# A change to a kernel

A Trainium2 kernel in raw Bass. Each change is traced through the code before it is run; then its result is given, and at the end why.

## The inputs

From the reference program:

~~~python
kernel_name = 'mk_recurrent_d2_jaxref_r8_4f5700'
~~~

The reference program's inputs, by name, type and shape:

~~~text
L0_attn_x: float32 [16, 256, 128]
L0_attn_Wq: float32 [128, 512]
L0_attn_Wk: float32 [128, 512]
L0_attn_Wv: float32 [128, 128]
L0_attn_Wg: float32 [128, 128]
L0_attn_Wgk1: float32 [128, 16]
L0_attn_Wgk2: float32 [16, 512]
L0_attn_bgk2: float32 [512]
L0_attn_Wo: float32 [128, 128]
L0_attn_gnw: float32 [32]
L0_ffn_Wg: float32 [8, 128]
L0_ffn_W1: float32 [8, 512, 128]
L0_ffn_b1: float32 [8, 512]
L0_ffn_Wo: float32 [128, 256]
L0_ffn_bo: float32 [128]
L1_attn_w_qkv: float32 [128, 384]
L1_attn_w_proj: float32 [128, 128]
L1_ffn_router_w: float32 [16, 128]
L1_ffn_router_bias: float32 [16]
L1_ffn_bank_mag: float32 [16, 128, 256]
L1_ffn_bank_freq: float32 [16, 128, 256]
L1_ffn_bank_phase: float32 [16, 256]
L1_ffn_bank_down: float32 [16, 256, 128]
L1_ffn_norm_w: float32 [128]
~~~

## The kernel

This version passes the check below. Parts that the changes do not touch are left out, as marked.

~~~python
import concourse.bass as bass
from concourse import mybir
from contextlib import ExitStack
F32 = mybir.dt.float32
BF16 = mybir.dt.bfloat16
I32 = mybir.dt.int32
ACT = mybir.ActivationFunctionType
ALU = mybir.AluOpType
AX = mybir.AxisListType.X
BLOCKED = "blocked"
NT = 32
NB = 16
NG = 8
E0, E1 = 8, 16
G0, G1 = 18, 20
# ... lines 16 to 21 stand in the diff
class Queues:
    ENG = ("pe", "act", "dve", "pool", "sp")
    def __init__(self, nc, ctx):
        self.sem = {e: ctx.enter_context(nc.semaphore(f"done_{e}")) for e in self.ENG}
        self.q = {e: [] for e in self.ENG}
        self.rings = {}
        self.two = {e: [] for e in self.ENG}
        self.clock = {e: 0.0 for e in self.ENG}
        self.latest = 0.0
        self.nc, self.ctx = nc, ctx
    def _flat(self, waits):
        ws = []
        for w in waits:
            ws += w if isinstance(w, (list, tuple)) else [w]
        for w in ws:
# ... lines 37 to 43 stand in the diff
        return end
    def op(self, e, f, *waits, us=0.2):
        ws = self._flat(waits)
        t = Tok(self.sem[e])
        if e != "pe":
            if len(self.two[e]) == 2:
                w = self.two[e].pop(0)
# ... lines 51 to 57 stand in the diff
        r = self.rings.setdefault(ring, [[], 0])
        if len(r[0]) < n:
            r[0].append([self.ctx.enter_context(self.nc.semaphore(f"dma_{ring}{len(r[0])}")), None])
        slot = r[0][r[1] % n]
        r[1] += 1
        ws = self._flat(([slot[1]] if slot[1] else [],) + waits)
        t = Tok(slot[0], (slot[1].val if slot[1] else 0) + 16, self._time(e, ws, us, more))
        t.used = True
        slot[1] = t
        self.q[e].append((ws, f, t, 16))
# ... lines 68 to 75 left out
    def write(self, e, eng):
        seen = {}
        for ws, f, t, inc in self.q[e]:
# ... lines 79 to 83 left out
            for k, (s, v) in need.items():
                eng.wait_ge(s, v)
# ... lines 86 to 93 left out
        self.t, self.free = t, []
class Buf:
    def __init__(self, ap, free=()):
        self.ap, self.free = ap, list(free)
def build(nc, A, out):
    ctx = ExitStack()
    with ctx:
        Q = Queues(nc, ctx)
        op, dma = Q.op, Q.dma
        words = 53200
        arena = ctx.enter_context(nc.sbuf_tensor("arena", [128, words], F32))
        at = [0]
        def sb(n, dt=F32):
            w = n if dt in (F32, I32) else (n + 1) // 2
            o = at[0]
            at[0] += w
            assert at[0] <= words, at[0]
# ... lines 111 to 120 stand in the diff
            us = max(64, r.free_size()) / 2400 * (4 if r.dtype == F32 else 1)
# ... lines 122 to 134 stand in the diff
            if s2 is None:
                return op(eng, lambda e: e.tensor_scalar(o, a, s1, None, f1), *w, us=cost(eng, o))
            return op(eng, lambda e: e.tensor_scalar(o, a, s1, s2, f1, f2), *w, us=cost(eng, o))
        def stt(o, a, s, b, f1, f2, *w):
            return op("dve", lambda e: e.scalar_tensor_tensor(o, a, s, b, f1, f2), *w, us=cost("dve", o))
        def cp(o, i, *w, eng="dve"):
            return op(eng, lambda e: e.tensor_copy(o, i), *w, us=cost(eng, o))
        def red(o, i, f, *w, negate=None):
# ... lines 143 to 148 stand in the diff
            return op("pool", lambda e: e.memset(o, v), *w, us=cost("pool", o))
        def bc(ap, axis, shape):
            return ap.unsqueeze(axis).to_broadcast(shape)
        def load(o, i, *w, us=0.6, more=2.5):
            return dma("sp", lambda e: e.dma_start(o, i), "ld", 24, *w, us=us, more=more)
# ... lines 154 to 166 left out
        identb = sb(128, BF16)
# ... lines 168 to 170 left out
        negTb = sb(128, BF16)
        half = sb(16)
# ... lines 173 to 181 left out
        ei = [sb(80, I32), sb(80, I32)]
        wts = [[sb(32), sb(32), sb(32)] for _ in range(2)]
        bt = sb(4 * 80)
        pht = sb(2 * 80)
        nscr = Buf(sb(512))
        cbuf = [Buf(sb(1024)) for _ in range(2)]
# ... lines 188 to 198 left out
        bufE, bufR, bufN = Buf(sb(1024)), Buf(sb(1024)), Buf(sb(1024))
        bufP = [Buf(sb(1024)) for _ in range(2)]
        bufQ = [Buf(sb(1024)) for _ in range(2)]
        bufK = [Buf(sb(1024)) for _ in range(2)]
        bufKT, bufAT = Buf(sb(1024)), Buf(sb(1024))
        bufV = [Buf(sb(256)) for _ in range(2)]
        bufS = Buf(sb(384))
        Stmp = sb(128)
        oT = Buf(sb(512))
        gscr = Buf(sb(512))
        X1 = at[0]
        at[0] = X0
        MF = sb(16384, BF16).rearrange("p (z c) -> p z c", z=2)
# ... lines 212 to 222 stand in the diff
        Wo0 = sb(256).rearrange("p (c d) -> p c d", c=2)
        rsc0 = Buf(arena[:, at[0]:at[0] + 3584])
        xsb0 = [Buf(sb(512)) for _ in range(2)]
        thb = [Buf(sb(256)) for _ in range(2)]
        hb = [Buf(sb(1024)) for _ in range(2)]
        yb0 = [Buf(sb(512)) for _ in range(2)]
        stage0 = yb0
        Y1 = at[0]
        at[0] = X1
        bufQs = Buf(sb(1024, BF16).rearrange("p (u c) -> p u c", u=2))
        bufKs = Buf(sb(1024, BF16).rearrange("p (u c) -> p u c", u=2))
# ... lines 234 to 241 stand in the diff
        at[0] = max(Y1, at[0])
        xTb = [Buf(sb(1024, BF16).rearrange("p (z c) -> p z c", z=2)) for _ in range(2)]
        print("words", X0, X1, Y1, at[0])
        xs = [nc.dram_tensor(f"xs{l}", (G * 512, 128), F32).ap() for l, G in enumerate((G0, G1))]
        ys = [nc.dram_tensor(f"ys{l}", (G * 512, 128), F32).ap() for l, G in enumerate((G0, G1))]
        xd = A["x"].rearrange("(t p) d -> p t d", p=128)
        t_x = [load(x[:, 0:4, :], xd[:, 0:4, :])]
        t_cst = load(cst, A["cst"])
        t_x += [load(x[:, 4 * g:4 * g + 4, :], xd[:, 4 * g:4 * g + 4, :]) for g in range(1, NG)]
        t_gk1, t_gk2 = load(Wgk1, A["Wgk1"]), load(Wgk2[0:17, :], A["Wgk2"])
        t_wq, t_wk, t_wvg = load(Wq, A["Wq"]), load(Wk, A["Wk"]), load(Wvg, A["Wvg"])
        t_rw = [load(rw[E0], A["rw0"]), load(rw[E1], A["rw1"])]
        t_wo, t_gnw = load(Wo, A["Wo"]), load(gnw, A["gnw"])
        t_b1 = load(b1e[0:8, :], A["b1"])
        t_half = fill(half, -0.5)
        zero = o_all[:, 24:32, :].rearrange("p t d -> p (t d)")
        t_zero = fill(zero, 0.0)
        t_one = [fill(g1T[b].ap[0:32, :], 1.0) for b in range(2)]
        t_sm = fill(smask, 1.0)
        t_sm = fill(smask.rearrange("p (c i) -> p c i", i=64)[:, :, 0:1], 0.0, t_sm)
        t_idb = cp(identb, ident, t_cst)
        t_trib = cp(trib, tri, t_cst)
# ... lines 264 to 285 stand in the diff
                v = xs[l].rearrange("(p r) d -> p (r d)", p=128)
                n = G * 512
                for o in range(0, n, 1024):
                    m = min(1024, n - o)
                    zt[l].append(dma("sp", lambda e, v=v, o=o, m=m: e.dma_start(v[:, o:o + m], zero[:, 0:m]), "zf", 20, t_zero))
                    yield
        t_wos = ts(Wo, Wo, gnw, 0.5, ALU.mult, ALU.mult, t_wo, t_gnw)
        st = [stats[:, 16 * i:16 * i + 16] for i in range(12)]
        t_n = [[None] * NG, [None] * NG]
        t_xT = [[None] * NG, [None] * NG]
        def norm(l, g, ready, free):
            k = st[g % 4]
            mu, va, rs = k[:, 0:4], k[:, 4:8], k[:, 8:12]
            xg, xo = x[:, 4 * g:4 * g + 4, :], xn[:, 4 * g:4 * g + 4, :]
            sq = nscr.ap.rearrange("p (t d) -> p t d", t=4)
            t = red(mu, xg, ALU.add, ready)
            t = ts(mu, mu, 1.0 / 128, None, ALU.mult, None, t)
            t = tt(xo, xg, bc(mu, 2, [128, 4, 128]), ALU.subtract, t, free)
            yield
            t = act(sq, xo, ACT.Square, t, nscr.free)
            t = red(va, sq, ALU.add, t)
# ... lines 307 to 313 stand in the diff
            b = take("B2")
            for k in range(4):
                t2 = tr(b.t[:, 128 * k:128 * k + 128], xn[:, 4 * g + k, :], ident, t, t_cst, b.free)
            t2 = act(xnT[:, 512 * g:512 * g + 512], b.t[:, :], ACT.Copy, t2, free)
            b.free = [t2]
            t_xT[l][g] = t2
            yield
        res, scat, ydone, tab = {}, {}, {}, {}
        def route(l, E, rs_):
            R = rs_.ap
# ... lines 324 to 364 left out
            N = 64 * E
# ... lines 366 to 454 left out
        s_tok = [[None] * NG, [None] * NG]
        n1, n2 = [0], [0]
        part_of = {}
        def gla1():
            for b in range(NB):
# ... lines 460 to 488 left out
                P, N = bufP[i2], bufN
# ... lines 490 to 527 left out
        def gla2():
            for b in range(NB):
# ... lines 530 to 592 left out
                t_o = act(o_all[:, 2 * b:2 * b + 2, :], k.t[:, 0:256].rearrange("p (u c) -> p u c", u=2), ACT.Copy, t, *zt)
# ... lines 594 to 599 left out
                of = o_all[:, 4 * g:4 * g + 4, :].rearrange("p t d -> p (t d)")
                o8 = of.rearrange("p (a c) -> p a c", c=32)
                gr = gring[g % 2]
                s3 = gscr.ap
                ms = ostats[:, 16 * g:16 * g + 16]
# ... lines 605 to 611 stand in the diff
                te = stt(s3, s3, 1.0, gr.ap, ALU.add, ALU.mult, te)
                t = tt(of, of, s3, ALU.mult, te, t)
                gscr.free = [t]
                gr.free = [te]
                yield
                k = take("A2")
                for c in range(4):
                    t2 = tr(k.t[:, 128 * c:128 * c + 128], o_all[:, 4 * g + c, :], ident, t, k.free)
                t3 = act(oT.ap, k.t[:, :], ACT.Copy, t2, oT.free)
                k.free = [t3]
                yield
                k = take("A2")
                for c in range(4):
                    t2 = mm(k.t[:, 128 * c:128 * c + 128], oT.ap[:, 128 * c:128 * c + 128], Wo, t3, t_wos, k.free)
# ... lines 626 to 630 left out
        up_done = [0, 0]
        h_tok = {}
        def rows(l, g, xsb):
            b = xsb[g % 2]
            src = xs[l][512 * g:512 * g + 512, :].rearrange("(j p) d -> p j d", p=128)
            return dma("sp", lambda e: e.dma_start(b.ap.rearrange("p (j d) -> p j d", j=4), src), "xs", 2, scat[l], b.free)
        def turn(l, g, xsb, ld):
            k = take("B2")
            for j in range(4):
                t = tr(k.t[:, 128 * j:128 * j + 128], xsb[g % 2].ap[:, 128 * j:128 * j + 128], ident, ld, k.free)
            xsb[g % 2].free = [t]
            b = xTb[g % 2]
            t = act(b.ap[:, 0, :], k.t[:, :], ACT.Copy, t, b.free)
            t = tt(b.ap[:, 1, :], k.t[:, :], b.ap[:, 0, :], ALU.subtract, t)
            k.free = [t]
            return t
        def up(l, E, W, g, j, k, *w):
            b = xTb[g % 2]
            c4 = slice(128 * j, 128 * j + 128)
            def f(e):
                v = e.value_load(ei[l][0:1, 4 * g + j:4 * g + j + 1], min_val=0, max_val=E - 1)
                for c in range(4):
                    hi = W[:, 0, bass.DynSlice(v * 512 + 128 * c, 128)]
                    lo = W[:, 1, bass.DynSlice(v * 512 + 128 * c, 128)]
                    o = k.t[:, 128 * c:128 * c + 128]
                    e.matmul(o, hi, b.ap[:, 0, c4], start=True, stop=False, skip_group_check=True)
                    e.matmul(o, hi, b.ap[:, 1, c4], start=False, stop=False, skip_group_check=True)
                    r = e.matmul(o, lo, b.ap[:, 0, c4], start=False, stop=True, skip_group_check=True)
                return r
            return op("pe", f, *w, us=0.9)
        def store(l, g, k, yb, t):
            y = yb[g % 2]
            t = cp(y.ap, k.t[:, :], t, y.free)
            k.free = [t]
            dst = ys[l][512 * g:512 * g + 512, :].rearrange("(j p) d -> p j d", p=128)
            t = dma("sp", lambda e: e.dma_start(dst, y.ap.rearrange("p (j d) -> p j d", j=4)), "ys", 8, t)
            y.free = [t]
            return t
# ... lines 669 to 674 stand in the diff
            ld = {0: rows(0, 0, xsb0), 1: rows(0, 1, xsb0)}
            t_turn = turn(0, 0, xsb0, ld[0])
            yield
            for g in range(G0):
                while up_done[1] < g - 1:
                    yield BLOCKED
                h = hb[g % 2]
                cur = t_turn
                for j in range(4):
                    k = take("B1")
                    t = up(0, E0, W1, g, j, k, cur, tw1, tab[0], k.free)
                    th = thb[j % 2]
                    tile = 4 * g + j
                    for c in range(2):
                        t2 = act(th.ap[:, 128 * c:128 * c + 128], k.t[:, 256 + 128 * c:384 + 128 * c], ACT.Tanh, t, th.free,
                                 scale=0.5, bias=bt[:, 80 * (2 + c) + tile:80 * (2 + c) + tile + 1])
                    t2 = ts(th.ap, th.ap, 1.0, None, ALU.add, None, t2)
                    for c in range(2):
                        t_h = stt(h.ap[:, 256 * j + 128 * c:256 * j + 128 * c + 128], k.t[:, 128 * c:128 * c + 128],
                                  bt[:, 80 * c + tile:80 * c + tile + 1], th.ap[:, 128 * c:128 * c + 128], ALU.add, ALU.mult, t2, h.free)
                    th.free = [t_h]
                    k.free = [t_h]
                    if j == 2 and g + 1 < G0:
                        t_turn = turn(0, g + 1, xsb0, ld[g + 1])
                        if g + 2 < G0:
                            ld[g + 2] = rows(0, g + 2, xsb0)
                    yield
                xTb[g % 2].free = [t]
                h_tok[0, g] = t_h
# ... lines 704 to 709 stand in the diff
                while up_done[0] <= g:
                    yield BLOCKED
                h = hb[g % 2]
                k = take("B2")
                for j in range(4):
                    for c in range(2):
                        t = mm(k.t[:, 128 * j:128 * j + 128], h.ap[:, 256 * j + 128 * c:256 * j + 128 * c + 128], Wo0[:, c, :], h_tok[0, g], t_wo0, k.free,
                               start=(c == 0), stop=(c == 1))
                    if j == 1:
                        yield
                h.free = [t]
                outs.append(store(0, g, k, yb0, t))
                up_done[1] = g + 1
# ... lines 723 to 729 stand in the diff
            for t_ in range(4 * g, 4 * g + 4):
                for k in range(2):
                    got.append(dma("pool", lambda e, t_=t_, k=k: e.indirect_dma_start(
# ... lines 733 to 739 stand in the diff
            yaf, ybf = sc.ap[:, 0:512], sc.ap[:, 512:1024]
            t = tt(ya, ya, bc(w1, 2, sh), ALU.mult, got, t_w[l])
            t1 = tt(yb_, yb_, bc(w2, 2, sh), ALU.mult, t)
            t = tt(yaf, yaf, ybf, ALU.add, t, t1)
            yield
            if l == 0:
                t1 = tt(yb_, bc(ws, 2, sh), bc(bo_b, 1, sh), ALU.mult, t, t_bo, eng="pool")
                t = tt(yaf, yaf, ybf, ALU.add, t, t1)
            else:
                ms = st[4 + g % 4][:, 0:4]
# ... lines 750 to 756 stand in the diff
            t1 = act(ybf, yaf, ACT.Tanh, t, scale=0.5)
            yield
            t = stt(yaf, ybf, 1.0, yaf, ALU.add, ALU.mult, t1)
            xg = x[:, 4 * g:4 * g + 4, :].rearrange("p t d -> p (t d)")
            while s_tok[l][g] is None:
                yield BLOCKED
            t = stt(yaf, yaf, 0.5, s_all[:, 4 * g:4 * g + 4, :].rearrange("p t d -> p (t d)"), ALU.mult, ALU.mult, t, s_tok[l][g])
            t = tt(xg, xg, yaf, ALU.add, t)
            sc.free = [t]
            x_tok[l][g] = t
            yield
        m1, m2 = [0], [0]
# ... lines 769 to 775 stand in the diff
            t3 = [fill(b.ap, 1.0, l0y) for b in bufVe]
            return t1, t2, t3
        def mha1():
            while 0 not in ydone:
                yield BLOCKED
            t_qs0, t_ks0, t_ve = mha_init()
            for b in range(NB):
                while t_xT[1][b // 2] is None or m2[0] < b - 1:
                    yield BLOCKED
                QK = bufQK[b % 2]
                V = bufVe[b % 2]
                for u in range(2):
                    tl = 2 * b + u
# ... lines 789 to 795 left out
                    t1 = act(q[:, :, 0:2, :], bc(pq, 2, sh), ACT.Copy, t, bufQs.free, t_qs0)
                    t2 = act(kk[:, :, :, 0, :], bc(pk, 2, sh), ACT.Copy, t, bufKs.free, t_ks0)
# ... lines 798 to 812 left out
                for u, rnd in ((0, 0), (1, 0), (1, 1)):
                    gs = range(4) if u == 0 else range(2 * rnd, 2 * rnd + 2)
                    w = 128 * (u + 1)
                    for i in range(4):
# ... lines 817 to 821 left out
                        kv = k.t[:, :].rearrange("p (n c) -> p n c", c=w)
# ... lines 823 to 828 left out
                Q2 = bufQ2[b % 2]
                k = take("A1")
                kb = k.t[:, :].bitcast(BF16)
                for u in range(2):
                    for g in range(4):
                        t = tr(kb[:, 256 * g + 128 * u:256 * g + 128 * u + 128], bufQs.ap[:, u, 128 * g:128 * g + 128], identb, tm, k.free)
                t7 = act(Q2.ap, kb.rearrange("p (g q) -> p g q", g=4), ACT.Copy, t, Q2.free)
                k.free = [t7]
                bufQs.free = [t]
                m_of[b] = (t6, t7, t3)
                m1[0] = b + 1
# ... lines 840 to 892 stand in the diff
                yt.free = [t]
                t3 = act(yT.ap, k.t[:, 0:256], ACT.Copy, t, yT.free)
                k.free = [t3]
                yield
                k = take("A2")
                for u in range(2):
                    t = mm(k.t[:, 128 * u:128 * u + 128], yT.ap[:, 128 * u:128 * u + 128], Wproj, t3, t_proj, k.free)
                yT.free = [t]
                t4 = act(s_all[:, 2 * b:2 * b + 2, :].rearrange("p t d -> p (t d)"), k.t[:, 0:256], ACT.Copy, t, x_tok[0][b // 2])
                k.free = [t4]
                if b % 2:
                    s_tok[1][b // 2] = t4
                yield
        tmf, t_dn = [], []
        def weights1():
            while s_tok[0][NG - 1] is None:
# ... lines 909 to 915 stand in the diff
        up1 = [0, 0]
        def ffn1_up():
# ... lines 918 to 995 stand in the diff
            for g in range(NG):
                yield from norm(0, g, [t_x[g]], [])
# ... lines 998 to 1020 stand in the diff
            while live:
                for z in sorted(live, key=lambda z: (z[0], z[1])):
                    Q.latest = 0.0
                    try:
                        r = next(z[2])
                    except StopIteration:
                        live.remove(z)
                        break
                    if r is not BLOCKED:
                        z[0] = max(z[0], Q.latest)
                        break
                else:
                    raise RuntimeError("all streams wait")
        def prelude():
            yield
            late["wo0"] = load(Wo0, A["Wo0"])
            late["bo"] = load(bo_b, A["bo"])
            late["qkv"] = load(Wqkv, A["Wqkv"])
            late["proj"] = load(Wproj, A["Wproj"])
            late["rb"] = load(rb, A["rb"])
# ... lines 1041 to 1054 stand in the diff
        block = ctx.enter_context(nc.Block())
        @block.tensor
        def _(eng):
            Q.write("pe", eng)
        @block.scalar
        def _(eng):
            Q.write("act", eng)
        @block.vector
        def _(eng):
            Q.write("dve", eng)
        @block.gpsimd
        def _(eng):
            Q.write("pool", eng)
        @block.sync
        def _(eng):
# ... lines 1070 to 1117 left out
~~~

## The check

Each version is built for the chip and then run in the instruction-level simulator with its race detector on. The run must end, and the outputs must be finite and agree with the reference within bounds. A version can fail by a data race, a semaphore race, a deadlock, NaN or inf, wrong values, a read of memory that it has not written, or a refusal by the build. The simulator fills memory that was never written with NaN and refuses most reads of bytes that still belong to an earlier tile.

## Change 1, to the kernel above

~~~diff
--- before.py
+++ after.py
@@ -16,6 +16,7 @@
 TWO_PI = 6.2831845
 INV2PI = 0.15915494309189535
 MAGIC = 12582912.0
+TABLES = {ACT.Exp: ("exp", "ln"), ACT.Tanh: ("exp",), ACT.Ln: ("ln",), ACT.Sin: ("sin",)}
 class Tok:
     def __init__(self, sem=None, val=None, at=0.0):
         self.sem, self.val, self.at, self.used = sem, val, at, False
@@ -37,7 +38,7 @@
             w.used = True
         return ws
     def _time(self, e, ws, us, more=0.0):
-        begin = max([self.clock[e]] + [w.at + 0.1 for w in ws])
+        begin = max([self.clock[e]] + [w.at + 0.15 for w in ws])
         self.clock[e] = begin + us
         end = begin + us + more
         self.latest = max(self.latest, end)
@@ -51,7 +52,7 @@
                 w.used = True
                 ws.append(w)
             self.two[e].append(t)
-        t.at = self._time(e, ws, us)
+        t.at = self._time(e, ws, us, 0.1 if e == "pe" else 0.0)
         self.q[e].append((ws, f, t, 1))
         return t
     def dma(self, e, f, ring, n, *waits, us=0.6, more=2.0):
@@ -111,10 +112,11 @@
             v = arena[:, o:o + w]
             return v if dt == F32 else v.bitcast(dt)
         banks = [Bank(ctx.enter_context(nc.psum_tensor(f"bank{i}", [128, 512], F32))) for i in range(8)]
-        rings = {r: [banks[2 * n:2 * n + 2], 0] for n, r in enumerate(("A1", "A2", "B1", "B2"))}
+        rings = {"A1": [banks[0:2], 0], "A2": [banks[2:4], 0], "A3": [banks[4:5], 0],
+                 "B1": [banks[5:7], 0], "B2": [banks[7:8], 0]}
         def take(r):
             s = rings[r]
-            b = s[0][s[1] % 2]
+            b = s[0][s[1] % len(s[0])]
             s[1] += 1
             return b
         def mm(o, l, r, *w, start=True, stop=True):
@@ -122,13 +124,20 @@
             return op("pe", lambda e: e.matmul(o, l, r, start=start, stop=stop, skip_group_check=True), *w, us=us)
         def tr(o, i, ident, *w):
             return op("pe", lambda e: e.transpose(o, i, ident), *w, us=0.055)
+        table = [None]
         def act(o, i, f, *w, scale=1.0, bias=0.0):
-            us = 0.19 + i.free_size() * 0.00083
+            us = 0.08 + i.free_size() * 0.00083
+            have = TABLES.get(f)
+            if have and table[0] not in have:
+                table[0] = have[0]
+                us += 1.28
+            if not isinstance(bias, float):
+                us += 0.09
             if f == ACT.Copy:
                 return op("act", lambda e: e.activation(o, i, f, scale=scale), *w, us=us)
             return op("act", lambda e: e.activation(o, i, f, scale=scale, bias=bias), *w, us=us)
         def cost(eng, a):
-            return 0.1 + a.free_size() * (0.00104 if eng == "dve" else 0.0018)
+            return 0.07 + a.free_size() * (0.00104 if eng == "dve" else 0.002)
         def tt(o, a, b, f, *w, eng="dve"):
             return op(eng, lambda e: e.tensor_tensor(o, a, b, f), *w, us=cost(eng, o))
         def ts(o, a, s1, s2, f1, f2, *w, eng="dve"):
@@ -143,6 +152,8 @@
             if negate:
                 return op("dve", lambda e: e.tensor_reduce(o, i, AX, f, negate=True), *w, us=cost("dve", i))
             return op("dve", lambda e: e.tensor_reduce(o, i, AX, f), *w, us=cost("dve", i))
+        def power(o, i, n, *w):
+            return op("pool", lambda e: e.tensor_tensor(o, i, half[:, 0:n], ALU.pow), *w, t_half, us=0.3 + 0.17 * n)
         def recip(o, i, *w):
             return op("dve", lambda e: e.reciprocal(o, i), *w, us=0.1 + 0.007 * i.free_size())
         def fill(o, v, *w):
@@ -212,11 +223,12 @@
         stage1 = [Buf(sb(1024)) for _ in range(2)]
         rsc1 = Buf(arena[:, at[0]:at[0] + 6144])
         DN = sb(4096)
-        rbuf = Buf(sb(2048))
+        rbuf = [Buf(sb(1024)) for _ in range(2)]
         xsb1 = [Buf(sb(512)) for _ in range(2)]
         yb1 = [Buf(sb(512)) for _ in range(2)]
         xnf = xn.rearrange("p t d -> p (t d)")
-        tb, ub = Buf(xnf[:, 0:2048]), Buf(xnf[:, 2048:4096])
+        tb = [Buf(xnf[:, 1024 * i:1024 * i + 1024]) for i in range(2)]
+        ub = [Buf(xnf[:, 2048 + 1024 * i:3072 + 1024 * i]) for i in range(2)]
         X1 = max(X1, at[0])
         at[0] = X1
         W1 = sb(8192, BF16).rearrange("p (z c) -> p z c", z=2)
@@ -234,8 +246,7 @@
         bufQK = [Buf(sb(2048, BF16).rearrange("p (z g q) -> p z g q", z=2, g=4)) for _ in range(2)]
         bufQ2 = [Buf(sb(1024, BF16).rearrange("p (g q) -> p g q", g=4)) for _ in range(2)]
         bufVe = [Buf(sb(288).rearrange("p (t h c) -> p t h c", t=2, h=16)) for _ in range(2)]
-        PT0 = Buf(sb(4096))
-        PT1 = Buf(sb(2048))
+        PT = [Buf(sb(3072)) for _ in range(2)]
         ry = Buf(sb(32))
         yt = Buf(sb(256))
         yT = Buf(sb(256))
@@ -264,22 +275,22 @@
         t_onb = cp(onesb, ones, t_cst)
         t_ngb = cp(negb, negm_c, t_cst)
         t_ngTb = cp(negTb, negmT_c, t_cst)
-        def split(dst, src, st, tok0, eng, n=1024):
+        def split(dst, src, st, tok0, n=1024):
             done = []
             for c in range(src.shape[1] // n):
                 b = st[c % 2]
                 b_ap = b.ap[:, 0:n]
                 tl = load(b_ap, src[:, n * c:n * c + n], b.free, tok0)
                 hi, lo = dst[:, 0, n * c:n * c + n], dst[:, 1, n * c:n * c + n]
-                t1 = cp(hi, b_ap, tl, eng=eng)
-                t2 = tt(lo, b_ap, hi, ALU.subtract, t1, eng=eng)
+                t1 = act(hi, b_ap, ACT.Copy, tl)
+                t2 = tt(lo, b_ap, hi, ALU.subtract, t1)
                 b.free = [t2]
                 done.append(t2)
                 yield
             return done
         tw1 = []
         def weights0():
-            tw1.extend((yield from split(W1, A["W1"], stage0, [], "pool", 512)))
+            tw1.extend((yield from split(W1, A["W1"], stage0, [], 512)))
         zt = [[], []]
         def zeros():
             for l, G in enumerate((G0, G1)):
@@ -307,7 +318,7 @@
             nscr.free = [t]
             t = ts(va, va, 1.0 / 128, 1e-5, ALU.mult, ALU.add, t)
             yield
-            t = tt(rs, va, half[:, 0:4], ALU.pow, t, t_half, eng="pool")
+            t = power(rs, va, 4, t)
             t = tt(xo, xo, bc(rs, 2, [128, 4, 128]), ALU.mult, t)
             t_n[l][g] = t
             yield
@@ -605,7 +616,7 @@
                 t = act(s3, of, ACT.Square, t_o, gscr.free)
                 t = red(ms, s3.rearrange("p (a c) -> p a c", c=32), ALU.add, t)
                 t = ts(ms, ms, 1.0 / 32, 1e-5, ALU.mult, ALU.add, t)
-                t = tt(ms, ms, half, ALU.pow, t, t_half, eng="pool")
+                t = power(ms, ms, 16, t)
                 te = act(s3, gr.ap, ACT.Tanh, t, t_g, scale=0.5)
                 yield
                 t = tt(o8, o8, bc(ms, 2, [128, 16, 32]), ALU.mult, t)
@@ -669,6 +680,8 @@
         def ffn0_up():
             while 0 not in scat:
                 yield BLOCKED
+            while len(tw1) < 8:
+                yield BLOCKED
             for b in xTb + thb + hb:
                 b.free = b.free + rsc0.free
             xsb0[0].free = xsb0[1].free = rsc0.free
@@ -704,6 +717,8 @@
                 up_done[0] = g + 1
         def ffn0_down():
             outs = []
+            while up_done[0] == 0:
+                yield BLOCKED
             yb0[0].free = yb0[0].free + tw1
             yb0[1].free = yb0[1].free + tw1
             for g in range(G0):
@@ -723,7 +738,8 @@
                 yield
             ydone[0] = outs
         x_tok = [[None] * NG, [None] * NG]
-        def comb(l, g):
+        got_of = {}
+        def fetch(l, g):
             sc = cbuf[g % 2]
             Y = sc.ap.rearrange("p (k t d) -> p k t d", k=2, t=4)
             got = []
@@ -733,7 +749,23 @@
                         Y[:, k, t_ % 4, :], None, ys[l][:, :],
                         bass.IndirectOffsetOnAxis(ap=slot_i[l][:, 32 * k + t_:32 * k + t_ + 1], axis=0)),
                         "ga", 16, ydone[l], sc.free, us=1.05, more=2.5))
-            yield
+            got_of[l, g] = got
+        def fetches(l):
+            while l not in ydone:
+                yield BLOCKED
+            if l == 0:
+                cbuf[0].free = tab[0]
+            for g in range(NG):
+                while g >= 2 and x_tok[l][g - 2] is None:
+                    yield BLOCKED
+                fetch(l, g)
+                yield
+        def comb(l, g):
+            while (l, g) not in got_of:
+                yield BLOCKED
+            sc = cbuf[g % 2]
+            Y = sc.ap.rearrange("p (k t d) -> p k t d", k=2, t=4)
+            got = got_of[l, g]
             sh = [128, 4, 128]
             w1, w2, ws = (w[:, 4 * g:4 * g + 4] for w in wts[l])
             ya, yb_ = Y[:, 0], Y[:, 1]
@@ -750,7 +782,7 @@
                 t1 = act(ybf, yaf, ACT.Square, t)
                 t1 = red(ms, yb_, ALU.add, t1)
                 t1 = ts(ms, ms, 1.0 / 128, 1e-6, ALU.mult, ALU.add, t1)
-                t1 = tt(ms, ms, half[:, 0:4], ALU.pow, t1, eng="pool")
+                t1 = power(ms, ms, 4, t1)
                 yield
                 t = tt(ya, ya, bc(ms, 2, sh), ALU.mult, t, t1)
                 t = tt(ya, ya, bc(nw, 1, sh), ALU.mult, t, t_nw, eng="pool")
@@ -769,7 +801,7 @@
         m_of = {}
         def mha_init():
             l0y = ydone[0]
-            for b in (bufQs, bufKs, *bufQK, *bufQ2, *bufVe, PT0, PT1, ry, yt, yT):
+            for b in (bufQs, bufKs, *bufQK, *bufQ2, *bufVe, *PT, ry, yt, yT):
                 b.free = list(l0y)
             t1 = fill(bufQs.ap, 0.0, l0y)
             t2 = fill(bufKs.ap, 1.0, l0y)
@@ -840,53 +872,55 @@
                 yield
         def mha2():
             sc = 8 ** -0.5
-            P0 = PT0.ap.rearrange("p (g i q) -> p g i q", g=4, i=4)
-            P1 = PT1.ap.rearrange("p (g i q) -> p g i q", g=4, i=4)
             for b in range(NB):
                 while m1[0] <= b:
                     yield BLOCKED
                 t6, t7, t_v = m_of[b]
                 KT, Q2 = bufQK[b % 2].ap[:, 1], bufQ2[b % 2].ap
-                te = []
-                for kt, rnd in ((0, 0), (0, 1), (1, 0)):
-                    gs = range(2 * rnd, 2 * rnd + 2) if kt == 0 else range(4)
-                    w = 256 if kt == 0 else 128
-                    qs = slice(256 - w, 256)
-                    PT, pb = ((P0, PT0), (P1, PT1))[kt]
+                V = bufVe[b % 2]
+                ko = None
+                for r in range(2):
+                    B = PT[r]
+                    P = (B.ap[:, 0:2048].rearrange("p (i g q) -> p i g q", g=2, i=4),
+                         B.ap[:, 2048:3072].rearrange("p (i g q) -> p i g q", g=2, i=4))
+                    te = []
+                    for kt in range(2):
+                        w = 256 - 128 * kt
+                        for i in range(4):
+                            k = take("A2")
+                            p = slice(32 * i, 32 * i + 25)
+                            for n in range(2):
+                                mm(k.t[:, w * n:w * n + w], KT[p, 2 * r + n, 128 * kt:128 * kt + 128], Q2[p, 2 * r + n, 128 * kt:256], t6, t7, k.free,
+                                   start=(n == 0), stop=False)
+                            kv = k.t[:, 0:2 * w].rearrange("p (n c) -> p n c", c=w)
+                            t = mm(kv[:, :, 0:128], identb, bc(negTb, 1, [128, 2, 128]), t_ngTb, start=False)
+                            t2 = act(P[kt][:, i], kv, ACT.Exp, t, B.free, scale=sc)
+                            k.free = [t2]
+                            te.append(t2)
+                            yield
+                    if r == 1:
+                        bufQK[b % 2].free = [t]
+                        bufQ2[b % 2].free = [t]
+                    ko = take("A3")
+                    ov = ko.t[:, 0:144].rearrange("p (u h c) -> p u h c", u=2, h=8)
                     for i in range(4):
-                        k = take("A2")
-                        p = slice(32 * i, 32 * i + 25)
-                        for n, g in enumerate(gs):
-                            mm(k.t[:, w * n:w * n + w], KT[p, g, 128 * kt:128 * kt + 128], Q2[p, g, qs], t6, t7, k.free,
-                               start=(n == 0), stop=False)
-                        kv = k.t[:, :].rearrange("p (n c) -> p n c", c=w)
-                        t = mm(kv[:, :, 0:128], identb, bc(negTb, 1, [128, len(gs), 128]), t_ngTb, start=False)
-                        t2 = act(PT[:, gs[0]:gs[0] + len(gs), i, :], kv, ACT.Exp, t, pb.free, scale=sc)
-                        k.free = [t2]
-                        te.append(t2)
+                        for n in range(2):
+                            h, hl = 8 * r + 4 * n + i, 4 * n + i
+                            mm(ov[:, 0, hl, :], P[0][:, i, n, 0:128], V.ap[:, 0, h, :], te, t_v, ko.free)
+                            mm(ov[:, 1, hl, :], P[0][:, i, n, 128:256], V.ap[:, 0, h, :], start=True, stop=False)
+                            t = mm(ov[:, 1, hl, :], P[1][:, i, n, :], V.ap[:, 1, h, :], start=False, stop=True)
                         yield
-                bufQK[b % 2].free = [t]
-                bufQ2[b % 2].free = [t]
-                V = bufVe[b % 2]
-                k = take("A2")
-                p0 = PT0.ap.rearrange("p (h q) -> p h q", h=16)
-                p1 = PT1.ap.rearrange("p (h q) -> p h q", h=16)
-                ov = k.t[:, 0:288].rearrange("p (u h c) -> p u h c", u=2, h=16)
-                for h in range(16):
-                    mm(ov[:, 0, h, :], p0[:, h, 0:128], V.ap[:, 0, h, :], te, t_v, k.free)
-                    mm(ov[:, 1, h, :], p0[:, h, 128:256], V.ap[:, 0, h, :], start=True, stop=False)
-                    t = mm(ov[:, 1, h, :], p1[:, h, :], V.ap[:, 1, h, :], start=False, stop=True)
-                    if h % 4 == 3:
-                        yield
-                PT0.free, PT1.free, V.free = [t], [t], [t]
-                r3 = ry.ap.rearrange("p (u h) -> p u h", u=2)
-                t1 = recip(r3, ov[:, :, :, 8:9].rearrange("p u h o -> p u (h o)"), t, ry.free)
-                y4 = yt.ap.rearrange("p (u h c) -> p u h c", u=2, h=16)
-                t2 = tt(y4, ov[:, :, :, 0:8], bc(r3, 3, [128, 2, 16, 8]), ALU.mult, t1, yt.free)
+                    B.free = [t]
+                    if r == 1:
+                        V.free = [t]
+                    r3 = ry.ap[:, 16 * r:16 * r + 16].rearrange("p (u h) -> p u h", u=2)
+                    t1 = recip(r3, ov[:, :, :, 8:9].rearrange("p u h o -> p u (h o)"), t, ry.free if r == 0 else [])
+                    y4 = yt.ap.rearrange("p (u h c) -> p u h c", u=2, h=16)[:, :, 8 * r:8 * r + 8, :]
+                    t2 = tt(y4, ov[:, :, :, 0:8], bc(r3, 3, [128, 2, 8, 8]), ALU.mult, t1, yt.free if r == 0 else [])
+                    ko.free = [t2]
+                    yield
                 ry.free = [t2]
-                k.free = [t2]
                 m2[0] = b + 1
-                yield
                 k = take("A2")
                 for u in range(2):
                     t = tr(k.t[:, 128 * u:128 * u + 128], yt.ap[:, 128 * u:128 * u + 128], ident, t2, k.free)
@@ -909,7 +943,7 @@
                 yield BLOCKED
             for b in stage1:
                 b.free = [s_tok[0][NG - 1]]
-            tmf.extend((yield from split(MF, A["MF"], stage1, [s_tok[0][NG - 1]], "pool")))
+            tmf.extend((yield from split(MF, A["MF"], stage1, [s_tok[0][NG - 1]])))
             while 1 not in tab or t_w[1] is None:
                 yield BLOCKED
             t_dn.append(load(DN, A["DN"], rsc1.free))
@@ -918,78 +952,82 @@
             while 1 not in scat or not t_dn:
                 yield BLOCKED
             end0 = [s_tok[0][NG - 1]]
-            tb.free = ub.free = scat[1] + t_xT[1]
-            rbuf.free = rsc1.free
+            for b in tb + ub:
+                b.free = scat[1] + t_xT[1]
+            for b in rbuf:
+                b.free = rsc1.free
             for b in xsb1 + yb1:
                 b.free = rsc1.free + end0
             ld = {0: rows(1, 0, xsb1), 1: rows(1, 1, xsb1)}
             t_turn = turn(1, 0, xsb1, ld[0])
             yield
-            p3 = pht.rearrange("p (c j) -> p j c", c=2)
-            for mg in range(G1 // 2):
-                while up1[1] < mg:
+            for g in range(G1):
+                while up1[1] < g - 1:
                     yield BLOCKED
-                for g in (2 * mg, 2 * mg + 1):
-                    cur = t_turn
-                    for j in range(4):
-                        k = take("B1")
-                        c0 = 1024 * (g % 2) + 256 * j
-                        cs = slice(c0, c0 + 256)
-                        t = up(1, E1, MF, g, j, k, cur, tmf, tab[1], k.free)
-                        t1 = act(tb.ap[:, cs], k.t[:, 0:256], ACT.Tanh, t, tb.free)
-                        t1 = act(ub.ap[:, cs], k.t[:, 256:512], ACT.Abs, t, ub.free)
-                        t1 = act(rbuf.ap[:, cs], k.t[:, 256:512], ACT.Relu, t, rbuf.free, scale=INV2PI)
-                        k.free = [t1]
-                        if j == 2 and g + 1 < G1:
-                            t_turn = turn(1, g + 1, xsb1, ld[g + 1])
-                            if g + 2 < G1:
-                                ld[g + 2] = rows(1, g + 2, xsb1)
-                        yield
-                    xTb[g % 2].free = [t]
-                r4 = rbuf.ap.rearrange("p (j c q) -> p (j c) q", j=8, c=2)
-                pb = p3[:, 8 * mg:8 * mg + 8, :]
-                t_r = None
+                T, U, R = tb[g % 2], ub[g % 2], rbuf[g % 2]
+                cur = t_turn
+                for j in range(4):
+                    k = take("B1")
+                    cs = slice(256 * j, 256 * j + 256)
+                    t = up(1, E1, MF, g, j, k, cur, tmf, tab[1], k.free)
+                    act(T.ap[:, cs], k.t[:, 0:256], ACT.Tanh, t, T.free)
+                    act(U.ap[:, cs], k.t[:, 256:512], ACT.Abs, t, U.free)
+                    t1 = act(R.ap[:, cs], k.t[:, 256:512], ACT.Relu, t, R.free, scale=INV2PI)
+                    k.free = [t1]
+                    if j == 2 and g + 1 < G1:
+                        t_turn = turn(1, g + 1, xsb1, ld[g + 1])
+                        if g + 2 < G1:
+                            ld[g + 2] = rows(1, g + 2, xsb1)
+                    yield
+                xTb[g % 2].free = [t]
+                t_up[g] = t1
+                up1[0] = g + 1
+        t_up = {}
+        def ffn1_mid():
+            for g in range(G1):
+                while up1[0] <= g:
+                    yield BLOCKED
+                T, U, R = tb[g % 2].ap, ub[g % 2].ap, rbuf[g % 2].ap
+                t_r = []
                 for c in range(2):
-                    rc = rbuf.ap.rearrange("p (j c q) -> p j c q", j=8, c=2)[:, :, c, :]
-                    pc = pht[:, 80 * c + 8 * mg:80 * c + 8 * mg + 8]
-                    t_r = tt(rc, rc, bc(pc, 2, [128, 8, 128]), ALU.add, t1, tab[1], eng="pool")
-                t = act(ub.ap, ub.ap, ACT.Exp, t1, scale=-1.0)
-                t = act(ub.ap, ub.ap, ACT.Ln, t, bias=1.0)
-                yield
-                t = stt(rbuf.ap, ub.ap, INV2PI, rbuf.ap, ALU.mult, ALU.add, t, t_r)
-                t = ts(ub.ap, rbuf.ap, MAGIC, None, ALU.add, None, t)
-                t = stt(ub.ap, ub.ap, MAGIC, rbuf.ap, ALU.subtract, ALU.subtract, t)
-                rbuf.free = [t]
-                yield
-                t = act(ub.ap, ub.ap, ACT.Sin, t, scale=-TWO_PI)
-                t_h = tt(tb.ap, tb.ap, ub.ap, ALU.mult, t, eng="pool")
-                ub.free = [t_h]
-                h_tok[1, mg] = t_h
-                up1[0] = mg + 1
+                    rc = R.rearrange("p (j c q) -> p j c q", j=4, c=2)[:, :, c, :]
+                    pc = pht[:, 80 * c + 4 * g:80 * c + 4 * g + 4]
+                    t_r.append(tt(rc, rc, bc(pc, 2, [128, 4, 128]), ALU.add, t_up[g], tab[1], eng="pool"))
+                t = act(U, U, ACT.Exp, t_up[g], scale=-1.0)
+                Q.q["act"].append(([], lambda e: e.preload_act_table_set("natural_log_exp_and_others"), Tok(), 0))
+                t = act(U, U, ACT.Ln, t, bias=1.0)
+                yield
+                t = stt(R, U, INV2PI, R, ALU.mult, ALU.add, t, t_r)
+                t = ts(U, R, MAGIC, None, ALU.add, None, t)
+                t = stt(U, U, MAGIC, R, ALU.subtract, ALU.subtract, t)
+                rbuf[g % 2].free = [t]
+                yield
+                t = act(U, U, ACT.Sin, t, scale=-TWO_PI)
+                t_h = tt(T, T, U, ALU.mult, t, eng="pool")
+                ub[g % 2].free = [t_h]
+                h_tok[1, g] = t_h
                 yield
         def ffn1_down():
             outs = []
-            for mg in range(G1 // 2):
-                while up1[0] <= mg:
+            for g in range(G1):
+                while (1, g) not in h_tok:
                     yield BLOCKED
-                for g in (2 * mg, 2 * mg + 1):
-                    k = take("B2")
-                    for j in range(4):
-                        def down(e, k=k, j=j, g=g):
-                            v = e.value_load(ei[1][0:1, 4 * g + j:4 * g + j + 1], min_val=0, max_val=E1 - 1)
-                            for c in range(2):
-                                h0 = 1024 * (g % 2) + 256 * j + 128 * c
-                                m = e.matmul(k.t[:, 128 * j:128 * j + 128], tb.ap[:, h0:h0 + 128],
-                                             DN[:, bass.DynSlice(v * 256 + 128 * c, 128)], start=(c == 0), stop=(c == 1), skip_group_check=True)
-                            return m
-                        t = op("pe", down, h_tok[1, mg], t_dn, k.free, us=0.5)
-                        if j == 1:
-                            yield
-                    outs.append(store(1, g, k, yb1, t))
-                    if g % 2:
-                        tb.free = [t]
-                        up1[1] = mg + 1
-                    yield
+                k = take("B2")
+                for j in range(4):
+                    def down(e, k=k, j=j, g=g):
+                        v = e.value_load(ei[1][0:1, 4 * g + j:4 * g + j + 1], min_val=0, max_val=E1 - 1)
+                        for c in range(2):
+                            h0 = 256 * j + 128 * c
+                            m = e.matmul(k.t[:, 128 * j:128 * j + 128], tb[g % 2].ap[:, h0:h0 + 128],
+                                         DN[:, bass.DynSlice(v * 256 + 128 * c, 128)], start=(c == 0), stop=(c == 1), skip_group_check=True)
+                        return m
+                    t = op("pe", down, h_tok[1, g], t_dn, k.free, us=0.5)
+                    if j == 1:
+                        yield
+                tb[g % 2].free = [t]
+                outs.append(store(1, g, k, yb1, t))
+                up1[1] = g + 1
+                yield
             ydone[1] = outs
         late = {}
         def first():
@@ -998,23 +1036,23 @@
             yield from route(0, E0, rsc0)
             yield from scatter(0)
         def mid():
-            while 0 not in ydone:
-                yield BLOCKED
-            cbuf[0].free = tab[0]
             for g in range(NG):
-                yield from comb(0, g)
+                while x_tok[0][g] is None:
+                    yield BLOCKED
                 yield from norm(1, g, [x_tok[0][g]], scat[0] + [s_tok[0][g]])
             rsc1.free = [s_tok[0][NG - 1]]
             late["ph"] = load(phe[0:16, :], A["phase"], cbuf[1].free)
             yield from route(1, E1, rsc1)
             cbuf[1].free = tab[1]
             yield from scatter(1)
+        def combs(l, odd):
+            for g in range(odd, NG, 2):
+                yield from comb(l, g)
         def last():
             od = out.rearrange("(t p) d -> p t d", p=128)
-            while 1 not in ydone:
-                yield BLOCKED
             for g in range(NG):
-                yield from comb(1, g)
+                while x_tok[1][g] is None:
+                    yield BLOCKED
                 dma("sp", lambda e, g=g: e.dma_start(od[:, 4 * g:4 * g + 4, :], x[:, 4 * g:4 * g + 4, :]), "out", 8, x_tok[1][g])
         def merge(gens):
             live = [[0.0, n, g] for n, g in enumerate(gens)]
@@ -1041,14 +1079,12 @@
             late["nw"] = load(nw, A["nw"])
         for _ in zeros():
             pass
-        for _ in weights0():
-            pass
         for _ in prelude():
             pass
         t_wo0, t_bo, t_qkv, t_proj, t_rb, t_nw = (late[k] for k in ("wo0", "bo", "qkv", "proj", "rb", "nw"))
         t_wo0 = ts(Wo0, Wo0, 0.5, None, ALU.mult, None, t_wo0, eng="pool")
         rsc0.free = []
-        merge([first(), gla1(), gla2(), ffn0_up(), ffn0_down(), mid(), mha1(), mha2(), weights1(), ffn1_up(), ffn1_down(), last()])
+        merge([first(), weights0(), gla1(), gla2(), ffn0_up(), ffn0_down(), fetches(0), combs(0, 0), combs(0, 1), mid(), mha1(), mha2(), weights1(), ffn1_up(), ffn1_mid(), ffn1_down(), fetches(1), combs(1, 0), combs(1, 1), last()])
         ends = [s[1] for r in Q.rings.values() for s in r[0]]
         Q.q["sp"].append((ends, None, Tok(), 0))
         Q.count()
~~~

### Trace

1. The diff, hunk by hunk.
 - `TABLES`, `_time` 0.1→0.15, PE `more` 0.1, `act`/`cost` figures: the timing model that orders emission.
 - `rings`: A1 banks 0-1, A2 2-3, A3 bank 4, B1 5-6, B2 bank 7 alone; `take` uses `len(s[0])`.
 - `power`: pool `tensor_tensor` pow with `half`, plus `t_half`.
 - `rbuf`, `tb`, `ub` become pairs of 1024 words; `PT0`/`PT1` become two of 3072.
 - `split`: high part on ACT, low part on DVE; `weights0` moves into the merge.
 - `ffn0_up` waits for 8 `tw1`; `ffn0_down` waits for `up_done[0]`.
 - `comb` loses its gathers to `fetch`/`fetches`; `combs` even and odd.
 - `mha2`: two rounds of 8 heads, output in A3.
 - `ffn1_up`/`ffn1_mid`/`ffn1_down`: one group each; an ACT table preload.

2. Space. `rbuf` 2·1024 = 2048, the old figure; `PT` 2·3072 = 6144 = 4096 + 2048; `tb`/`ub` cover `xnf` 0..4095 as before. No growth.

3. `split`. Could a low part be read early? W1 has 8·512 = 4096 columns, so 8 chunks of 512, and `while len(tw1) < 8` holds `ffn0_up` until all are emitted; `up` then waits on `tw1`. `stage0` is `yb0`. `rsc0` spans 3584 words = xsb0 1024 + thb 512 + hb 2048, ending where `yb0` starts. `ffn0_down` appends `tw1` to `yb0` after `up_done[0]` is nonzero, hence after `tw1` is full. Closed.

4. `power`. `half` is 16 wide, n is 4 or 16, all SBUF operands; GpSimd needs no PSUM. `t_half` is now waited for everywhere. Closed.

5. `fetches`. For g = 0, 1 the buffers are `cbuf[0]` (free = `tab[0]`) and `cbuf[1]`. For g = 2, `x_tok[l][0]` must exist, and `comb` sets `sc.free = [t]` just before `x_tok`. For g = 7 the same with 5. `mid` waits for `x_tok[0][7]` before the phase load uses `cbuf[1].free`. Level 1 fetches need `ydone[1]`, far later. Closed by `sc.free`.

6. `mha2`. Head index: h = 8r + 4n + i equals 4g + i with g = 2r + n. `P[0][:, i]` is [128,2,256], like `kv` with w = 256; for kt = 1 it is [128,2,128]. n = 0 has start, which clears the bank's bits; n = 1 overwrites its own columns; the mask matmul adds to both. The Trainium skill's PSUM page describes exactly that clear-and-overwrite. Is A3 held across yields with a second taker? Only `mha2` takes A3, and r = 1 waits on `ko.free = [t2]`. `yt.free` is waited for at r = 0 on DVE, ahead of r = 1 in the same queue. Closed.

7. `ffn1` buffers. Trip g = 0: free lists are `scat[1] + t_xT[1]` and `rsc1.free`. Trip g = 2 needs `up1[1] >= 1`, so down(0) was emitted, hence mid(0): `rbuf[0].free`, `ub[0].free` and `tb[0].free` are set. g = 19 needs down(17). `t_r` now carries both pool adds. The preload stands between Exp and Ln in the ACT queue with increment 0, as the final sp entry has; how `write` treats it lies in omitted lines.

8. Bank B2, now one bank. Who takes it? `norm`, `route` and `turn` take, fill, evacuate and set `free` within one step. `ffn0_down` and `ffn1_down` do not: after `k = take("B2")` there is `if j == 1: yield` with the bank half filled, and `k.free` is replaced only in `store`. Formerly the next `take` gave the other bank of two. Now `s[1] % 1` is always 0: bank 7.
 Can another taker run in that gap? `ffn1_up` at j == 2 calls `turn(1, g + 1, ...)`. Its four `tr` write columns 0..511 of bank 7 and wait only on `k.free`, which still names the previous store's copy. That is satisfied, so nothing stops them.

9. Does the merge actually interleave them? A stream's key becomes `Q.latest`, the end of its last step. Take the middle trip g = 5. `ffn1_mid` emits `t_h`, a pool multiply costing 0.07 + 1024·0.002 ≈ 2.1 µs after a Sin of about 0.9 plus perhaps 1.28 for its table. Down(5) has an older key, so its first half tends to be emitted soon after `h_tok[1, 5]` appears. Its matmuls begin at `t_h.at + 0.15`, so its key goes to about `t_h.at + 1.25`, several µs ahead. Meanwhile `up1[1]` is 5, and `while up1[1] < g - 1` lets up(6) run all four j, with turn(7) at j == 2. Its steps carry keys of roughly PE end plus 1.1 µs. Over 19 turns at least one falling in a gap is very likely, though exact keys depend on omitted streams. `ffn0` has the same pattern with 17 further turns, its first half waiting on `h_tok[0, g]`; there its keys may often finish first.

10. What follows. PE order: down j = 0, 1 write columns 0..255; turn's transposes overwrite 0..511; ACT copies and DVE subtracts; `k.free = [t]`. Down j = 2, 3 pass the new `k.free`, so they wait for the turn's readers and write columns 256..511 with start. `store` copies all 512: columns 0..255 now hold transposed x rows in place of down outputs for tiles j = 0, 1. The TensorE page of the Trainium skill has matmuls start and complete in program order, so the two PE writes are ordered; every read by ACT or DVE is waited for. So no race and no NaN: finite activations take the wrong place, and reach `ys` and then the output. `skip_group_check=True` keeps the matmuls from a group complaint.

11. Could a late transpose wait for a cycle? The half-emitted down waits only on earlier emitted tokens, so no deadlock.

12. Weighing. Buffers, heads, gathers and weights close. The one open fault is bank 7, held over a yield by the down streams while `turn` can take it again. It depends on the emission order, which the modelled times make very likely, and it shows as finite wrong rows. The forecast is wrong values.

Verdict before the run: it gives wrong values (chance of passing: 13 in 100).

### Result

The version passed the check.

## Why change 1 passed

A near version failed with a data race:

~~~text
RaceCondition: Single-core race (core 0)
READ(arena) without proper synchronization with prior op WRITE(arena) which is Activation instruction #622, but this READ is only synchronized with Activation instructions through #621.
Prior Instruction I-19747 : ACT Activation wait:S[done_act]>=620 out=[dt.float32@arena_set+6144:[[53200, 128], [1, 1024]]] in=[dt.float32@arena_set+6144:[[53200, 128], [1, 1024]], 0, -1, 0] func=ActivationFunctionType.Exp  update:S[done_act]++1
[cut]
~~~

From that version to this one:

~~~diff
--- before.py
+++ after.py
@@ -995,5 +995,5 @@
                     t_r.append(tt(rc, rc, bc(pc, 2, [128, 4, 128]), ALU.add, t_up[g], tab[1], eng="pool"))
                 t = act(U, U, ACT.Exp, t_up[g], scale=-1.0)
-                op("act", lambda e: e.preload_act_table_set("natural_log_exp_and_others"), us=0.0)
+                Q.q["act"].append(([], lambda e: e.preload_act_table_set("natural_log_exp_and_others"), Tok(), 0))
                 t = act(U, U, ACT.Ln, t, bias=1.0)
                 yield
~~~

The easiest place to break is the table preload that `ffn1_mid` puts between Exp and Ln. The printed code gives the mechanism: each engine has one counting semaphore, and `op` appends its entry with increment 1. In the near version the preload was such an `op`, so it too raised `done_act`, without an explicit wait on Exp. Its increment could stand in for Exp's, and a reader waiting for Exp's count could pass early.

The message fits. Exp is Activation #622, writes 1024 words in place and waits for `S[done_act]>=620`; the READ is synchronized only through #621. The cut message does not name the reader; it is likely the Ln that reads `U`.

The passing line, `Q.q["act"].append(([], lambda e: e.preload_act_table_set(...), Tok(), 0))`, has increment 0 and bypasses `op`, so it adds nothing to `done_act` or `two`. Ln's wait through `t` then needs Exp itself.

The second risk is bank 7, B2's only bank, held over a yield by the down streams. The simulator's pass shows no harmful overlap in the emitted order; the printed lines do not prove that for every schedule.

On a chip. No chip run of this version is shown, and a pass in the simulator leaves that open.

The trace in hindsight. Step 9 went wrong. It said `up1[1]` lets "up(6) run all four j" in the gap and called a collision very likely. But `begin = max([self.clock[e]] + ...)` and `self.clock[e] = begin + us` push the modelled PE clock past the half-emitted down. If that clock is P, the down stream's key is about P + 0.1, while one further `up` step (0.9 on PE, plus 0.1) ends at P + 1.0 or later. So at most about one `up` step fits in the gap, and only the step with `j == 2` calls `turn`. The guard `while up1[1] < g - 1` also stops `up` at group g + 2 until down(g) has finished. Whether up(g + 1) had already passed `j == 2` was never counted. Steps 10 and 12 rest on that. Step 8 is also loose where it says that the turn's transposes "wait only on `k.free`": `turn` passes `ld` to each `tr` as well, though that load does not protect the bank.

The single bank is a real fragility, still present in the passing version. Step 7 noticed the preload's increment 0 but left it to `write`, never asking what increment 1 would do to Ln's wait.

To carry over. When an instruction is added to a queue whose waits count completions on one semaphore, check whether its own increment can stand in for the one a neighbour waits for. When a bank is held over a yield, count how many steps of the other stream the emission clock admits before calling an overlap likely.
